# A change to a kernel

A Trainium2 kernel in raw Bass. Each change is traced through the code before it is run; then its result is given, and at the end why.

## The inputs

The reference program's inputs, by name, type and shape:

~~~text
x: float32 [1250, 512]
src: int32 [21250]
dst: int32 [21250]
edge_attr_128: float32 [21250, 128]
edge_attr_64: float32 [21250, 64]
L0_gnn_W_e: float32 [64, 512]
L0_gnn_b_e: float32 [512]
L0_gnn_W1: float32 [512, 1024]
L0_gnn_b1: float32 [1024]
L0_gnn_g1: float32 [1024]
L0_gnn_beta1: float32 [1024]
L0_gnn_W2: float32 [1024, 512]
L0_gnn_b2: float32 [512]
L0_gnn_g2: float32 [512]
L0_gnn_beta2: float32 [512]
L0_gnn_eps: float32 []
L1_gnn_W1: float32 [512, 640]
L1_gnn_b1: float32 [512]
L1_gnn_W2: float32 [512, 512]
L1_gnn_b2: float32 [512]
L1_gnn_W_ih: float32 [1536, 512]
L1_gnn_W_hh: float32 [1536, 512]
L1_gnn_b_ih: float32 [1536]
L1_gnn_b_hh: float32 [1536]
L1_gnn_gamma: float32 [512]
L1_gnn_beta: float32 [512]
L1_gnn_run_mean: float32 [512]
L1_gnn_run_var: float32 [512]
~~~

## The kernel

This version passes the check below. Parts that the changes do not touch are left out, as marked.

~~~python
from contextlib import ExitStack
import concourse.bass as bass
from concourse import mybir
F32 = mybir.dt.float32
F32R = mybir.dt.float32r
I32 = mybir.dt.int32
ALU = mybir.AluOpType
ACT = mybir.ActivationFunctionType
P = 128
N, E, D = 1250, 21250, 512
ED0, ED1 = 64, 128
H0 = 2 * D
EPS = 1e-5
KD = D // P
KH = H0 // P
GROUP = 12
TILES = -(-E // P)
GROUPS = -(-TILES // GROUP)
CHUNK = 4
CHUNKS = -(-TILES // CHUNK)
STEPS = -(-TILES // 2)
BLOCKS = -(-N // P)
RAW, ADD_BANKS, PLACE_BANKS, MSG, HOT, RING = 14, 2, 3, 6, 3, 3
SUM_LAG = 2
TURN_X = 3
BE_HI, BE_LO, WITH_BE = 64, 96, 97
COPY_AFTER, TURN_AFTER, ADD_AFTER = 0, 1, 1
FIN = 4
XB = 2
XQ = BLOCKS // XB
NODE_CHUNKS = [(0, 4 * P), (4 * P, 3 * P), (7 * P, N - 7 * P)]
COLS = {}
# ... lines 33 to 36 left out
NCOLS = sum(w for _, w in COLS.values())
KB = 1024
def rows_in(block):
    return min(P, N - block * P)
def blocks_of(q):
    at, w = NODE_CHUNKS[q]
    return range(at // P, -(-(at + w) // P))
def gnn_program(nc, x, src, dst, attr0, attr1, W_e, b_e, W1, W2, V1h, V1e, v_b1, V2, v_b2, Wg, cols, out):
    with ExitStack() as ctx:
        base = -(-nc.sbuf_base // 64) * 64
        A0 = base + 10 * KB + KB // 2
        B0 = A0 + 64 * KB
        def at(name, shape, dt, offset):
            return nc.alloc_sbuf_tensor_at(name, shape, dt, offset=offset)
        def sem(name):
            return ctx.enter_context(nc.semaphore(name))
        def psum(name, shape):
            return ctx.enter_context(nc.psum_tensor(name, shape, F32))
        small = [base]
        def keep(name, width, dt=F32, parts=P):
            t = at(name, [parts, width], dt, small[0])
            small[0] += -(-width * 4 // 64) * 64
            assert small[0] <= A0, name
            return t
        src_sb = keep("src_sb", TILES, I32)
# ... lines 62 to 85 left out
        def vec(name, k=0):
            return col[:, COLS[name][0] + k:COLS[name][0] + k + 1]
# ... lines 88 to 98 left out
        agg = [at("agg0", [P, KD, N], F32, B0 + 20 * KB), at("agg1", [P, KD, N], F32, B0)]
        raw = [[at(f"raw{L}_{i}", [P, RAW // 2, D], F32, offset) for i, offset in enumerate(halves)]
               for L, halves in enumerate(((A0, B0), (B0 + 80 * KB, B0 + 108 * KB)))]
        attr = [at("attr0_sb", [P, RING, CHUNK * P], F32, B0 + 42 * KB),
                at("attr1_sb", [P, RING, CHUNK * P], F32, A0 + 20 * KB)]
        attr_hl = at("attr_hl", [P, RING, CHUNK * P], F32R, B0 + 48 * KB)
        attr_hi = at("attr_hi", [P, RING, CHUNK * P], F32R, B0 + 32 * KB)
        attr_lo = at("attr_lo", [P, RING, CHUNK * P], F32R, B0 + 20 * KB)
        msg_hi = [at("msg_hi0", [P, MSG, D], F32R, B0 + 68 * KB), at("msg_hi1", [P, MSG, D], F32R, A0 + 40 * KB)]
        msg_whole = at("msg_whole", [P, MSG, D], F32, B0 + 68 * KB)
        msg_lo = [at("msg_lo0", [P, MSG, D], F32R, B0 + 80 * KB), at("msg_lo1", [P, MSG, D], F32R, B0 + 96 * KB)]
        hot = [at("hot0", [P, HOT, CHUNK, P], F32R, B0 + 92 * KB), at("hot1", [P, HOT, CHUNK, P], F32R, A0 + 34 * KB)]
        sums = [at("sums0", [P, 2, D], F32, B0 + 54 * KB), at("sums1", [P, 2, D], F32, A0 + 52 * KB)]
        lf_msg = [at("lf_msg0", [P, D], F32, B0 + 60 * KB), at("lf_msg1", [P, D], F32, B0 + 38 * KB)]
        lf_hot = [at("lf_hot0", [P, P], F32, B0 + 18 * KB), at("lf_hot1", [P, P], F32, B0 + 94 * KB)]
        We_raw = at("We_raw", [P, D], F32, B0 + 62 * KB)
        attr_1 = at("attr_1", [WITH_BE, RING, CHUNK * P], F32R, B0 + 104 * KB)
        We_hi = at("We_hi", [WITH_BE, D], F32R, B0 + 64 * KB)
        We_lh = at("We_lh", [P, D], F32R, B0 + 66 * KB)
        V1e_sb = at("V1e_sb", [P, D], F32, A0 + 28 * KB)
        V1e_hi = at("V1e_hi", [P, D], F32R, A0 + 30 * KB)
        V1e_lo = at("V1e_lo", [P, D], F32R, A0 + 26 * KB)
        h_hi = at("h_hi", [P, KD, N], F32R, B0)
        h_lo = at("h_lo", [P, KD, N], F32R, B0 + 20 * KB)
        s_hi = at("s_hi", [P, KH, N], F32R, B0 + 40 * KB)
        s_lo = at("s_lo", [P, KH, N], F32R, B0 + 80 * KB)
        pre = at("pre", [P, 2, N], F32, B0 + 120 * KB)
        y_t = at("y_t", [P, KD, N], F32, B0)
        rows = at("rows", [P, BLOCKS, D], F32, A0)
        V1h_raw = at("V1h_raw", [P, KD, D], F32, A0 + 20 * KB)
        V1h_hi = at("V1h_hi", [P, KD, D], F32R, B0 + 20 * KB)
        V1h_lo = at("V1h_lo", [P, KD, D], F32R, B0 + 28 * KB)
        x1_hi = at("x1_hi", [P, KD, N], F32R, B0 + 40 * KB)
        x1_lo = at("x1_lo", [P, KD, N], F32R, B0 + 60 * KB)
        table_sb = at("table_sb", [P, 2, D], F32, A0 + 56 * KB)
        vb1_bc = at("vb1_bc", [P, D], F32, B0 + 36 * KB)
        lnx = at("lnx", [P, 2, D], F32, B0 + 96 * KB)
        V2_raw = at("V2_raw", [P, KD, D], F32, A0 + 56 * KB)
        V2_hi = at("V2_hi", [P, KD, D], F32R, B0 + 100 * KB)
        V2_lo = at("V2_lo", [P, KD, D], F32R, B0 + 108 * KB)
        r_hi = at("r_hi", [P, KD, N], F32R, B0 + 80 * KB)
        r_lo = at("r_lo", [P, KD, N], F32R, B0)
        deg_r = at("deg_r", [P, N], F32R, B0 + 128 * KB)
        v_b2_raw = at("v_b2_raw", [2, D], F32, B0 + 38 * KB)
        m_hi = at("m_hi", [P, KD, N], F32R, A0 + 32 * KB)
        m_lo = [at(f"m_lo{q}", [P, KD, w], F32R, offset)
                for q, ((_, w), offset) in enumerate(zip(NODE_CHUNKS, (B0 + 32 * KB, A0 + 52 * KB, A0 + 58 * KB)))]
        Wg_raw = at("Wg_raw", [P, 2 * KD * 3 * P], F32, A0 + 20 * KB)
        Wg_hi = [at("Wg_hi0", [P, 2, KD, 3, P], F32R, B0 + 20 * KB), at("Wg_hi1", [P, 2, KD, 3, P], F32R, B0 + 8 * KB)]
        Wg_lo = [at("Wg_lo0", [P, 2, KD, 3, P], F32R, B0 + 116 * KB), at("Wg_lo1", [P, 2, KD, 3, P], F32R, B0 + 80 * KB)]
        Wh_raw = at("Wh_raw", [P, KD * 3 * P], F32, B0 + 122 * KB)
        g_r = at("g_r", [P, 2, 512], F32, B0)
        g_z = at("g_z", [P, 2, 512], F32, B0 + 4 * KB)
        g_n = at("g_n", [P, 512], F32, B0 + 112 * KB)
        g_d = at("g_d", [P, 512], F32, B0 + 114 * KB)
        bn_t = at("bn_t", [P, KD, N], F32, B0 + 92 * KB)
        g_h = at("g_h", [P, 512], F32, A0)
        g_b = at("g_b", [P, 512], F32, A0 + 2 * KB)
        fin = at("fin", [P, FIN, D], F32, A0 + 20 * KB)
        assert B0 + 128 * KB + 4 * N <= nc.sbuf_usable_end
        table_dram = nc.dram_tensor("table_dram", [N, D], F32).ap()
        tables = [x, table_dram]
        banks = psum("banks", [P, 8, 512])
        bank = [banks[:, b, :] for b in range(8)]
# ... lines 163 to 187 left out
        table_mm, table_ready = map(sem, ("table_mm", "table_ready"))
# ... lines 189 to 195 left out
        dve_step = sem("dve_step")
        (add_mm, added, relued, low, hot_ready, summed, window_copied, window_turned, window_added,
         attr_high, attr_split) = ([sem(f"{n}{L}") for L in range(2)] for n in (
             "add_mm", "added", "relued", "low", "hot_ready", "summed", "window_copied", "window_turned",
             "window_added", "attr_high", "attr_split"))
        placed, primed = ([sem(f"{n}{L}") for L in range(2)] for n in ("placed", "primed"))
        gathered = [sem(f"gathered{i}") for i in range(RAW)]
        attr_in = [[sem(f"attr_in{L}_{i}") for i in range(RING)] for L in range(2)]
        lf_free, lf_idx_ready, lf_gathered, lf_attr_in, lf_mm, lf_msg_steps, lf_hot_ready, lf_summed, lf_copied, lf_turned, lf_added = (
            [sem(f"{n}{L}") for L in range(2)] for n in (
                "lf_free", "lf_idx_ready", "lf_gathered", "lf_attr_in", "lf_mm", "lf_msg_steps", "lf_hot_ready",
                "lf_summed", "lf_copied", "lf_turned", "lf_added"))
        attr_dram, attr_parts = [attr0, attr1], [ED0, ED1]
        left_value = any_left[0:1, 0:1]
        def wait(engine, semaphore, value):
            if not isinstance(value, int) or value > 0:
                engine.wait_ge(semaphore, value)
        def wait_gathered(engine, L, t):
            before = L * len(range(t % RAW, TILES, RAW))
            engine.wait_ge(gathered[t % RAW], (before + t // RAW + 1) * 16)
        def odd(t):
            return t % 2 == 1
        def rows_of(L, t):
            slot = t % RAW
            return raw[L][slot * 2 // RAW][:, slot % (RAW // 2), :]
        def whole(L, t):
            return L == 0 and t % 4 == 3
        def lows(L, tiles):
            return len([t for t in range(tiles) if not whole(L, t)])
        def step_tiles(j):
            return range(2 * j, min(TILES, 2 * j + 2))
        def edge_bank(t):
            i = t // 2
            return place_bank[i % PLACE_BANKS] if odd(t) else add_bank[i % ADD_BANKS]
        def last_step(g):
            return (min(TILES, (g + 1) * GROUP) - 1) // 2
        def chunk_tiles(c):
            return range(c * CHUNK, min(TILES, (c + 1) * CHUNK))
        def chunk_done(c):
            return chunk_tiles(c).stop
        def feature_major(b):
            return b[:, :].rearrange("p (k n) -> p k n", k=KD)
        block = ctx.enter_context(nc.Block())
        @block.sync
        def _(sp):
            def load_chunk(L, c):
                parts = attr_parts[L]
                wait(sp, attr_split[L], c - RING + 1)
                for h in range(P // parts):
                    sp.dma_start(attr[L][h * parts:(h + 1) * parts, c % RING, :],
                                 attr_dram[L][:, c * CHUNK * P:(c + 1) * CHUNK * P]
                                 ).then_inc(attr_in[L][c % RING], 16)
            def load_leftover_attr(L):
                sp.wait_ge(flag_ready, 1)
                left = sp.value_load(left_value, min_val=0, max_val=1)
                with sp.If(left > 0):
                    with sp.Fori(0, TILES) as t:
                        sp.wait_ge(lf_free[L], t + 1)
                        sp.dma_start(attr[L][0:attr_parts[L], 0, 0:P],
                                     attr_dram[L][:, bass.ds(t * P, P)]).then_inc(lf_attr_in[L], 16)
                    sp.wait_ge(agg_done[L], 1)
            by_block = x.rearrange("(t p) d -> p t d", p=P)
            sp.dma_start(src_sb[:, :], src[:, 0:TILES]).then_inc(src_in, 16)
            for c in range(RING):
                load_chunk(0, c)
# ... lines 261 to 276 left out
            sp.dma_start(V1e_sb[:, :], V1e).then_inc(v1e_in, 16)
            sp.dma_start(vb1_bc[:, :], v_b1.partition_broadcast(P)).then_inc(rows_in_done, 16)
            sp.dma_start(v_b2_raw[:, :], v_b2.partition_broadcast(2)).then_inc(vb2_in, 16)
            for b in range(BLOCKS):
                sp.wait_ge(table_ready, b + 1)
# ... lines 282 to 289 left out
            for c in range(RING, CHUNKS):
                load_chunk(1, c)
                if c == 3 * RING:
                    for i in range(2):
                        sp.wait_ge(table_out[i], 16 * (BLOCKS // 2))
                k = c - 3 * RING
                if 0 <= k < KD:
                    sp.dma_start(V2_raw[:, k, :], V2[k * P:(k + 1) * P, :]).then_inc(v2_in, 16)
            load_leftover_attr(1)
            sp.wait_ge(agg_done[1], 1)
            for m in range(KD):
                if m:
                    sp.wait_ge(wg_split, m)
                part = slice(0, (1 if m == 0 else 2) * KD * 3 * P)
                sp.dma_start(Wg_raw[:, part], Wg[m][:, part]).then_inc(wg_in, 16)
            for b in range(BLOCKS):
# ... lines 306 to 308 left out
            for i in range(FIN):
                sp.wait_ge(fin_out[i], 16 * len(range(i, BLOCKS, FIN)))
        @block.gpsimd
        def _(pool):
            def in_register(name, value):
                pool.reg_mov(counts[name], pool.to_reg(value))
                return counts[name]
            counts = {name: pool.alloc_register(f"count_{name}") for name in ("one", "other")}
            def wait_table(L):
                if L == 0:
                    pool.wait_ge(src_in, 16)
                else:
                    for i in range(2):
                        pool.wait_ge(table_out[i], 16 * (BLOCKS // 2))
            def gather(L, t):
                if L == 1:
                    wait_table(1)
                elif t == 2:
                    pool.wait_ge(attr_in[0][0], 32)
                if t >= RAW and odd(t):
                    pool.wait_ge(placed[L], (t - RAW) // 2 + 1)
                elif t >= RAW:
                    pool.wait_ge(low[L], lows(L, t - RAW + 1))
                pool.indirect_dma_start(rows_of(L, t), None, tables[L],
                                        bass.IndirectOffsetOnAxis(ap=src_sb[:, t:t + 1], axis=0)
                                        ).then_inc(gathered[t % RAW], 16)
            def gather_leftover(L):
                pool.wait_ge(flag_ready, 1)
                left = pool.value_load(left_value, min_val=0, max_val=1)
                with pool.If(left > 0):
                    with pool.Fori(0, TILES) as t:
                        pool.wait_ge(lf_free[L], t + 1)
                        nc.gpsimd.tensor_copy(lf_idx[:, :], src_sb[:, bass.ds(t, 1)]).then_inc(lf_idx_ready[L], 1)
                        copied = in_register("one", t + 1)
                        wait_table(L)
                        pool.wait_ge(lf_idx_ready[L], copied)
                        pool.indirect_dma_start(rows_of(L, RAW // 2), None, tables[L],
                                                bass.IndirectOffsetOnAxis(ap=lf_idx[:, :], axis=0)
                                                ).then_inc(lf_gathered[L], 16)
            def rstd(n, slot):
                pool.wait_ge(var_ready, n)
                nc.gpsimd.tensor_tensor(moments[:, slot * 4 + 2:slot * 4 + 3], moments[:, slot * 4 + 1:slot * 4 + 2],
                                        minus_half[:, 0:1], ALU.pow).then_inc(rstd_ready, 1)
# ... lines 352 to 355 left out
            nc.gpsimd.memset(v_b2_hl[:, :].bitcast(F32), 0.0).then_inc(pool_consts, 1)
            pool.wait_ge(pool_consts, 5)
            nc.gpsimd.affine_select(out=ident[:, :], in_=ident[:, :], compare_op=ALU.not_equal, fill=1.0, base=0,
                                    pattern=[[-1, P]], channel_multiplier=1).then_inc(pool_consts, 1)
            pool.wait_ge(src_in, 16)
            n = 0
            for L in range(2):
# ... lines 363 to 365 left out
                if L == 0:
                    for c in range(KH + KD):
                        n += 1
                        rstd(n, c % 2)
                else:
                    n += 1
                    pool.wait_ge(var_ready, n)
                    nc.gpsimd.tensor_tensor(bn_scale[:, :], bn_scale[:, :], minus_half[:, :],
                                            ALU.pow).then_inc(rstd_ready, 1)
                for b in range(BLOCKS):
                    n += 1
                    rstd(n, b % 2)
                if L == 0:
                    pool.wait_ge(back_turned, BLOCKS)
                    for k in range(KD):
                        nc.gpsimd.memset(agg[1][:, k, :], 0.0).then_inc(agg_zero, 1)
                    nc.gpsimd.memset(deg_r[:, :].bitcast(F32), 0.0).then_inc(agg_zero, 1)
        @block.tensor
        def _(pe):
            def product(acc, terms, start=True, stop=True):
                passes = [(a, b) for a_hi, a_lo, b_hi, b_lo in terms for a, b in ((a_hi, b_hi), (a_hi, b_lo), (a_lo, b_hi))]
                for i, (a, b) in enumerate(passes):
                    mm = nc.tensor.matmul(acc, a, b, start=start and i == 0,
                                          stop=stop and i == len(passes) - 1)
                return mm
            def keep_busy(turns):
                for _ in range(turns):
                    nc.tensor.transpose(bank[3][:, 0:P], ident[:, :], ident[:, :])
            def edge_product(L, t):
                i, c, ks = t // 2, t // CHUNK, slice(t % CHUNK * P, (t % CHUNK + 1) * P)
                if t % CHUNK == 0:
                    pe.wait_ge(attr_split[L], c + 1)
                if odd(t):
                    pe.wait_ge(placed[L], i + 1)
                else:
                    wait(pe, added[L], i - ADD_BANKS + 1)
                if L == 0:
                    passes = [(attr_1[:, c % RING, ks], We_hi[:, :]), (attr_hl[:, c % RING, ks], We_lh[:, :])]
                else:
                    hi, lo = attr_hi[:, c % RING, ks], attr_lo[:, c % RING, ks]
                    passes = [(hi, V1e_hi[:, :]), (hi, V1e_lo[:, :]), (lo, V1e_hi[:, :])]
                for n, (features, W) in enumerate(passes):
                    mm = nc.tensor.matmul(edge_bank(t), features, W, start=n == 0 and not odd(t),
                                          stop=n == len(passes) - 1, skip_group_check=odd(t))
                mm.then_inc(add_mm[L], 1)
            def prime(L):
                anything = (We_hi[0:1, :], x1_hi[0:1, 0, 0:D])[L]
                for b in place_bank:
                    mm = nc.tensor.matmul(b, ones_row[:, :], anything, start=True, stop=True)
                mm.then_inc(primed[L], 1)
                if L == 0:
                    keep_busy(12)
            def sum_product(L, t):
                g, c = t // GROUP, t // CHUNK
                start, stop = t % GROUP == 0, t % GROUP == GROUP - 1 or t == TILES - 1
                if whole(L, t):
                    pe.wait_ge(relued[L], t + 1)
                else:
                    pe.wait_ge(low[L], lows(L, t + 1))
                if t % CHUNK == 0:
                    pe.wait_ge(hot_ready[L], c + 1)
                if start:
                    wait(pe, window_added[L], g - 1)
                acc, h = sum_bank[g % 2], hot[L][:, c % HOT, t % CHUNK, :]
                if whole(L, t):
                    mm = nc.tensor.matmul(acc, h.bitcast(F32), msg_whole[:, t % MSG, :], start=start, stop=stop)
                else:
                    nc.tensor.matmul(acc, h, msg_hi[L][:, t % MSG, :], start=start, stop=False)
                    mm = nc.tensor.matmul(acc, h, msg_lo[L][:, t % MSG, :], start=False, stop=stop)
                if L == 1 and t == chunk_tiles(c).stop - 1:
                    mm = degrees(c)
                mm.then_inc(summed[L], 1)
            def degrees(c):
                tiles = chunk_tiles(c)
                g = tiles.start // GROUP
                if tiles.start % GROUP == 0:
                    wait(pe, degree_added, g)
                for t in tiles:
                    stop = t % GROUP == GROUP - 1 or t == TILES - 1
                    mm = nc.tensor.matmul(degree_bank[0:2, 0:P], ones_r[:, :], hot[1][:, c % HOT, t % CHUNK, :],
                                          start=t % GROUP == 0, stop=stop)
                return mm
            def turn_window(L, g):
                pe.wait_ge(window_copied[L], g + 1)
                for k in range(KD):
                    tr = nc.tensor.transpose(sum_bank[g % 2][:, k * P:(k + 1) * P], sums[L][:, g % 2, k * P:(k + 1) * P],
                                             ident[:, :])
                tr.then_inc(window_turned[L], 1)
            def turn_x(b):
                pe.wait_ge(x_in_done[b // XB], 16)
                if b == 0:
                    pe.wait_ge(base_copied, 1)
                else:
                    pe.wait_ge(agg_start, b)
                for k in range(KD):
                    tr = nc.tensor.transpose(start_bank[:, k * P:(k + 1) * P], x_in[:, b, k * P:(k + 1) * P], ident[:, :])
                tr.then_inc(x_turned, 1)
            def edges(L):
                prime(L)
                for j in range(STEPS + SUM_LAG + TURN_AFTER):
                    if j < STEPS:
                        for t in step_tiles(j):
                            edge_product(L, t)
                    if L == 0 and j == TURN_X + BLOCKS + 1:
                        pe.wait_ge(left_ready, 1)
                        pe.wait_ge(agg_start, BLOCKS)
                        nc.tensor.matmul(misc[0:1, 16:17], left_n[:, 0:1], ones[:, 0:1], start=True,
                                         stop=True).then_inc(left_counted, 1)
                    if 0 <= j - SUM_LAG < STEPS:
                        for t in step_tiles(j - SUM_LAG):
                            sum_product(L, t)
                    if L == 0 and 0 <= j - TURN_X < BLOCKS:
                        turn_x(j - TURN_X)
                    for g in range(GROUPS):
                        if last_step(g) + SUM_LAG + TURN_AFTER == j:
                            turn_window(L, g)
            def leftover(L):
                pe.wait_ge(flag_ready, 1)
                left = pe.value_load(left_value, min_val=0, max_val=1)
                with pe.If(left > 0):
                    K, W = attr_parts[L], (We_raw, V1e_sb)[L]
                    with pe.Fori(0, TILES) as t:
# ... lines 488 to 490 left out
                        if L == 0:
                            mm = nc.tensor.matmul(lf_bank[:, :], ones[BE_HI:BE_HI + 1, :], be_raw[BE_HI:BE_HI + 1, :],
                                                  start=False, stop=True)
                        mm.then_inc(lf_mm[L], 1)
                        for b in range(BLOCKS):
                            pe.wait_ge(lf_hot_ready[L], t * BLOCKS + b + 1)
                            mm = nc.tensor.matmul(sum_bank[0][:, :], lf_hot[L][:, :], lf_msg[L][:, :], start=True, stop=True)
                            if L == 1:
                                mm = nc.tensor.matmul(degree_bank[0:2, 0:P], ones[:, 0:2], lf_hot[L][:, :], start=True, stop=True)
                            mm.then_inc(lf_summed[L], 1)
                            pe.wait_ge(lf_copied[L], t * BLOCKS + b + 1)
                            for k in range(KD):
# ... lines 503 to 506 left out
            def first_product(L, q, acc, terms, start):
                for k, term in enumerate(terms):
                    pe.wait_ge(agg_low[L], q * KD + k + 1)
                    mm = product(acc, [term], start=start and k == 0, stop=k == len(terms) - 1)
                return mm
# ... lines 512 to 523 left out
                def terms(m, q, chunks):
                    ms, (a, w) = slice(m * P, (m + 1) * P), NODE_CHUNKS[q]
                    return [(W_hi[:, k, ms], W_lo[:, k, ms], X_hi[:, k, a:a + w], X_lo[:, k, a:a + w]) for k in chunks]
# ... lines 527 to 585 left out
            def gate(m, q, source, g):
                a, w = NODE_CHUNKS[q]
                X_hi = (m_hi, x1_hi)[source][:, :, a:a + w]
                X_lo = m_lo[q][:, :, :] if source == 0 else x1_lo[:, :, a:a + w]
                return [(Wg_hi[m % 2][:, source, k, g, :], Wg_lo[m % 2][:, source, k, g, :],
                         X_hi[:, k, :], X_lo[:, k, :]) for k in range(KD)]
# ... lines 592 to 598 left out
            for m in range(KD):
                ms = slice(m * P, (m + 1) * P)
                pe.wait_ge(v2_split, m + 1)
                for q, (a, w) in enumerate(NODE_CHUNKS):
# ... lines 603 to 609 left out
                    mm = first_product(1, q, acc, terms, False) if m == 0 else product(acc, terms, start=False)
                    mm.then_inc(m_mm, 1)
                    n += 1
            def turn_back(blocks):
                for b in blocks:
                    r = rows_in(b)
                    if b >= 8:
                        pe.wait_ge(fin_ready, b - 3)
                    for k in range(KD):
                        tr = nc.tensor.transpose(last_bank[b][0:r, k * P:(k + 1) * P], bn_t[:, k, b * P:b * P + r], ident[:, :])
                    tr.then_inc(fin_turned, 1)
# ... lines 621 to 659 left out
        def _(act):
            def copy(to, of):
                return nc.scalar.activation(to, of, ACT.Copy)
            def copy_window(L, g):
                act.wait_ge(summed[L], min(TILES, (g + 1) * GROUP))
                if g >= 2:
                    act.wait_ge(window_turned[L], g - 1)
                copy(sums[L][:, g % 2, :], sum_bank[g % 2]).then_inc(window_copied[L], 1)
            def high_features(L, c):
                act.wait_ge(attr_in[L][c % RING], (c // RING + 1) * (32, 16)[L])
                if c >= RING:
                    act.wait_ge(add_mm[L], chunk_done(c - RING))
                copy((attr_hl, attr_hi)[L][:, c % RING, :], attr[L][:, c % RING, :]).then_inc(attr_high[L], 1)
                if L == 0:
                    copy(attr_1[0:ED0, c % RING, :], attr[0][0:ED0, c % RING, :]).then_inc(attr_high[0], 1)
            def place(L, t):
                i = t // 2
                wait_gathered(act, L, t)
                if i == 0:
                    act.wait_ge(primed[L], 1)
                elif i >= PLACE_BANKS:
                    last = t - 2 * PLACE_BANKS
                    if whole(L, last):
                        act.wait_ge(relued[L], last + 1)
                    else:
                        act.wait_ge(low[L], lows(L, last + 1))
                copy(edge_bank(t), rows_of(L, t)).then_inc(placed[L], 1)
            def message_high(L, t):
                if odd(t):
                    act.wait_ge(add_mm[L], t + 1)
                else:
                    act.wait_ge(added[L], t // 2 + 1)
                wait(act, summed[L], t - MSG + 1)
                to = msg_whole if whole(L, t) else msg_hi[L]
                nc.scalar.activation(to[:, t % MSG, :], edge_bank(t) if odd(t) else rows_of(L, t),
                                     ACT.Relu).then_inc(relued[L], 1)
            def start_sums(b):
                r = rows_in(b)
                act.wait_ge(x_turned, b + 1)
                if b == 0:
                    act.wait_ge(eps_ready, 1)
                nc.scalar.activation(agg[0][:, :, b * P:b * P + r], feature_major(start_bank)[:, :, 0:r], ACT.Identity,
                                     scale=one_eps[:, 0:1]).then_inc(agg_start, 1)
            def edges(L):
                if L == 1:
                    act.wait_ge(table_mm, BLOCKS)
                for c in range(2):
                    high_features(L, c)
                place(L, 1)
                for j in range(STEPS + SUM_LAG + COPY_AFTER):
                    if 0 < j <= STEPS and 2 * j - 1 < TILES:
                        message_high(L, 2 * j - 1)
                    if 2 * j + 3 < TILES:
                        place(L, 2 * j + 3)
                    if 2 * j < TILES:
                        message_high(L, 2 * j)
                    if L == 0 and 0 <= j - TURN_X < BLOCKS:
                        start_sums(j - TURN_X)
                    if odd(j) and 2 <= (j + 3) // 2 < CHUNKS:
                        high_features(L, (j + 3) // 2)
                    for g in range(GROUPS):
                        if last_step(g) + SUM_LAG + COPY_AFTER == j:
                            copy_window(L, g)
            def high_of_sums(L, hi):
                act.wait_ge(agg_done[L], 1)
                for a, w in NODE_CHUNKS:
                    for k in range(KD):
                        copy(hi[:, k, a:a + w], agg[L][:, k, a:a + w]).then_inc(agg_high[L], 1)
            act.dma_start(dst_i[:, :], dst).then_inc(dst_in, 16)
            for h in range(2):
                act.dma_start(We_raw[h * ED0:(h + 1) * ED0, :], W_e).then_inc(we_in, 16)
            act.dma_start(be_raw[BE_HI:WITH_BE, :], b_e.partition_broadcast(WITH_BE - BE_HI)).then_inc(we_in, 16)
            act.dma_start(col[:, :], cols).then_inc(cols_in, 16)
            edges(0)
            high_of_sums(0, h_hi)
            def silu(c):
                act.wait_ge(bn_ready, c + 1)
                to = pre[:, c % 2, :] if c < KH else y_t[:, c - KH, :]
                at4 = 4 * (c % 2)
                for a, w in NODE_CHUNKS if c == KH + KD - 1 else [(0, N)]:
                    nc.scalar.activation(to[:, a:a + w], pre[:, c % 2, a:a + w], ACT.Silu, scale=moments[:, at4 + 2:at4 + 3],
                                         bias=moments[:, at4 + 3:at4 + 4]).then_inc(silu_done, 1)
            n = 0
            for c in range(KH + KD):
                if c == KH:
                    silu(c - 1)
                for q, (a, w) in enumerate(NODE_CHUNKS):
                    act.wait_ge(mlp_mm, n + 1)
                    if c >= 2 and q == 0:
                        act.wait_ge(s_split, min(c - 1, KH))
                        act.wait_ge(silu_done, c - 1)
                    nc.scalar.activation(pre[:, c % 2, a:a + w], bank[2 + n % 6][:, 0:w], ACT.Identity,
                                         bias=vec("b1", c) if c < KH else vec("b2", c - KH)).then_inc(mlp_out, 1)
                    n += 1
                    if q == 0 and c not in (0, KH):
# ... lines 755 to 769 left out
            def last_norm(blocks):
                for b in blocks:
                    r, at4 = rows_in(b), 4 * (b % 2)
                    act.wait_ge(fin_bias, b + 1)
                    if b >= FIN:
                        act.wait_ge(fin_out[b % FIN], 16 * (b // FIN))
                    nc.scalar.activation(fin[0:r, b % FIN, :], last_bank[b][0:r, :], ACT.Identity,
                                         scale=moments[0:r, at4 + 2:at4 + 3],
                                         bias=moments[0:r, at4 + 3:at4 + 4]).then_inc(fin_ready, 1)
# ... lines 779 to 800 left out
        def _(dve):
            steps = [0]
            def link(ins):
                steps[0] += 1
                ins.then_inc(dve_step, 1)
                dve.wait_ge(dve_step, steps[0])
            def low_part(to, value, high):
                return nc.vector.tensor_tensor(to, value, high.bitcast(F32), ALU.subtract)
            def split(hi, lo, raw):
                link(nc.vector.tensor_copy(hi, raw))
                return low_part(lo, raw, hi)
            def count_left():
                link(nc.vector.tensor_scalar(dst_left[:, :], in_window[:, :], 0.0, None, ALU.is_lt))
                link(nc.vector.scalar_tensor_tensor(dst_left[:, :], in_window[:, :], float(P - 1), dst_left[:, :],
                                                    ALU.is_gt, ALU.add))
                link(nc.vector.scalar_tensor_tensor(dst_left[:, :], dst_f[:, :], 0.0, dst_left[:, :], ALU.is_ge, ALU.mult))
                link(nc.vector.tensor_reduce(left_n[:, 0:1], dst_left[:, :], mybir.AxisListType.X, ALU.add))
                link(nc.vector.scalar_tensor_tensor(dst_left[:, :], dst_f[:, :], 1.0, dst_left[:, :], ALU.add, ALU.mult))
                link(nc.vector.tensor_scalar(dst_left[:, :], dst_left[:, :], -1.0, None, ALU.add))
                nc.vector.nop().then_inc(left_ready, 1)
            def left_flag():
                dve.wait_ge(left_counted, 1)
                nc.vector.tensor_scalar(any_left[0:1, :], misc[0:1, 16:17], 0.0, None, ALU.is_gt).then_inc(flag_ready, 1)
            dve.wait_ge(dst_in, 16)
            nc.vector.tensor_copy(dst_f[:, :], dst_i[:, :]).then_inc(dst_ready, 1)
# ... lines 826 to 837 left out
            link(split(be_hi[be, :], be_lo[be, :], be_raw[be, :]))
            link(nc.vector.tensor_scalar(be_lo[be, :], be_lo[be, :], ident[be, BE_LO:BE_LO + 1], None, ALU.mult))
            nc.vector.scalar_tensor_tensor(We_hi[be, :], be_hi[be, :].bitcast(F32), ident[be, BE_HI:BE_HI + 1], be_lo[be, :],
                                           ALU.mult, ALU.add).then_inc(we_split, 1)
            dve.wait_ge(cols_in, 16)
            nc.vector.tensor_scalar(one_eps[:, :], vec("eps"), 1.0, None, ALU.add).then_inc(eps_ready, 1)
            dve.wait_ge(base_ready, 1)
            nc.vector.tensor_scalar(base_sb[:, :], misc[:, 0:GROUPS], float(N - P), None, ALU.min).then_inc(base_copied, 1)
            dve.wait_ge(base_copied, 1)
            for g in range(GROUPS):
                ts = slice(g * GROUP, min(TILES, (g + 1) * GROUP))
                i = nc.vector.tensor_scalar(in_window[:, ts], dst_f[:, ts], base_sb[:, g:g + 1], None, ALU.subtract)
            link(i)
            link(nc.vector.tensor_copy(base_i[:, :], base_sb[:, :]))
            def low_features(L, c):
                dve.wait_ge(attr_high[L], (c + 1) * (2, 1)[L])
                s = c % RING
                if L == 0:
                    i = low_part(attr_hl[ED0:P, s, :], attr[0][ED0:P, s, :], attr_hl[ED0:P, s, :])
                else:
                    i = low_part(attr_lo[:, s, :], attr[1][:, s, :], attr_hi[:, s, :])
                i.then_inc(attr_split[L], 1)
            def one_hots(L, c):
                if c >= HOT:
                    dve.wait_ge(summed[L], chunk_done(c - HOT))
                tiles = chunk_tiles(c)
                nodes = iota_f[:, :].unsqueeze(1).broadcast_to([P, len(tiles), P])
                own = in_window[:, tiles.start:tiles.stop].unsqueeze(2).broadcast_to([P, len(tiles), P])
                nc.vector.tensor_tensor(hot[L][:, c % HOT, 0:len(tiles), :], nodes, own, ALU.is_equal).then_inc(hot_ready[L], 1)
            def low_message(L, t):
                dve.wait_ge(relued[L], t + 1)
                nc.vector.scalar_tensor_tensor(msg_lo[L][:, t % MSG, :], edge_bank(t) if odd(t) else rows_of(L, t), 0.0,
                                               msg_hi[L][:, t % MSG, :].bitcast(F32), ALU.max,
                                               ALU.subtract).then_inc(low[L], 1)
            def add_product(L, t):
                wait_gathered(dve, L, t)
                dve.wait_ge(add_mm[L], t + 1)
                nc.vector.tensor_tensor(rows_of(L, t), edge_bank(t), rows_of(L, t),
                                        ALU.add).then_inc(added[L], 1)
            def add_window(L, g):
                first_node = dve.value_load(base_i[0:1, g:g + 1], min_val=0, max_val=N - P)
                if g == 0 and L == 0:
                    dve.wait_ge(agg_start, BLOCKS)
                elif g == 0:
                    dve.wait_ge(agg_zero, KD + 1)
                dve.wait_ge(window_turned[L], g + 1)
                if g:
                    dve.wait_ge(window_added[L], g)
                here = agg[L][:, :, bass.ds(first_node, P)]
                nc.vector.tensor_tensor(here, feature_major(sum_bank[g % 2]), here, ALU.add).then_inc(window_added[L], 1)
                if L == 1:
                    if g:
                        dve.wait_ge(degree_added, g)
                    here = deg_r[0:2, bass.ds(first_node, P)]
                    nc.vector.tensor_tensor(here, degree_bank[0:2, 0:P], here.bitcast(F32), ALU.add).then_inc(degree_added, 1)
            def add_step(L, g):
                step = last_step(g) + SUM_LAG + ADD_AFTER
                return max(step, TURN_X + BLOCKS) if L == 0 and g == 0 else step
            W1_FIRST = 2
            def split_w1(m):
                ms = slice(m * P, (m + 1) * P)
                split(W1_hi[:, :, ms], W1_lo[:, :, ms], W1_raw[:, :, ms]).then_inc(w1_split, 1)
            def split_w2(k):
                split(W2_hi[:, k, :], W2_lo[:, k, :], W2_raw[:, k, :]).then_inc(w2_split, 1)
            def split_v2(m):
                ms = slice(m * P, (m + 1) * P)
                split(V2_hi[:, :, ms], V2_lo[:, :, ms], V2_raw[:, :, ms]).then_inc(v2_split, 1)
            def split_wh():
                dve.wait_ge(wh_in, 16)
                wh = [t[:, 1, :, :, :].rearrange("p k g n -> p (k g n)") for t in (Wg_hi[0], Wg_lo[0])]
                split(*wh, Wh_raw[:, :]).then_inc(wh_split, 1)
            def edges(L):
                for c in range(2):
                    low_features(L, c)
                one_hots(L, 0)
                if L == 1:
                    split_wh()
                for j in range(STEPS + SUM_LAG + ADD_AFTER + 1):
                    if j < STEPS:
                        add_product(L, 2 * j)
                    for t in (2 * j - 2, 2 * j - 1):
                        if 0 <= t < TILES and not whole(L, t):
                            low_message(L, t)
                    if not odd(j) and 2 <= (j + 2) // 2 < CHUNKS:
                        low_features(L, (j + 2) // 2)
                    if odd(j) and (j + 1) // 2 < CHUNKS:
                        one_hots(L, (j + 1) // 2)
                    if L == 0 and j == 6:
                        count_left()
                    if L == 0 and j == TURN_X + BLOCKS + 3:
                        left_flag()
                    for g in range(GROUPS):
                        if add_step(L, g) == j:
                            add_window(L, g)
                    if L == 0 and j == STEPS:
                        dve.wait_ge(w1_in, 16 * KD)
                        for m in range(W1_FIRST):
                            split_w1(m)
                leftover(L)
            def leftover(L):
                dve.wait_ge(flag_ready, 1)
                left = dve.value_load(left_value, min_val=0, max_val=1)
                with dve.If(left > 0):
# ... lines 941 to 944 left out
                    with dve.Fori(0, TILES) as t:
                        dve.wait_ge(lf_gathered[L], t * 16 + 16)
                        dve.wait_ge(lf_mm[L], t + 1)
                        nc.vector.tensor_copy(lf_dst[:, :], dst_left[:, bass.ds(t, 1)]).then_inc(lf_msg_steps[L], 1)
                        nc.vector.tensor_tensor(lf_msg[L][:, :], lf_bank[:, :], rows_of(L, RAW // 2),
                                                ALU.add).then_inc(lf_msg_steps[L], 1)
                        dve.wait_ge(lf_msg_steps[L], t * 3 + 2)
                        nc.vector.tensor_scalar(lf_msg[L][:, :], lf_msg[L][:, :], 0.0, None,
                                                ALU.max).then_inc(lf_msg_steps[L], 1)
                        dve.wait_ge(lf_msg_steps[L], t * 3 + 3)
# ... lines 955 to 974 left out
            def low_of_sums(L, hi, lo):
                for q, (a, w) in enumerate(NODE_CHUNKS):
                    for k in range(KD):
                        dve.wait_ge(agg_high[L], q * KD + k + 1)
                        low_part(lo[:, k, a:a + w], agg[L][:, k, a:a + w], hi[:, k, a:a + w]).then_inc(agg_low[L], 1)
            def add_stats(slot, parts, q, value):
                at = slot * 18 + q * 6
                return nc.vector.bn_stats(stats[0:parts, at:at + 6], value)
            def variance(slot, parts, n):
                link(nc.vector.bn_aggr(moments[0:parts, slot * 4:slot * 4 + 2], stats[0:parts, slot * 18:slot * 18 + 6 * n]))
                at4 = slot * 4 + 1
                nc.vector.tensor_scalar(moments[0:parts, at4:at4 + 1], moments[0:parts, at4:at4 + 1], EPS, None,
                                        ALU.add).then_inc(var_ready, 1)
# ... lines 988 to 990 left out
            def rstd_now():
                rstds[0] += 1
                dve.wait_ge(rstd_ready, rstds[0])
            def node_stats(c, q):
                a, w = NODE_CHUNKS[q]
                dve.wait_ge(mlp_out, 3 * c + q + 1)
                return add_stats(c % 2, P, q, pre[:, c % 2, a:a + w])
            def split_hidden(c):
                dve.wait_ge(silu_done, c + 1)
                split(s_hi[:, c, :], s_lo[:, c, :], pre[:, c % 2, :]).then_inc(s_split, 1)
            for c in range(KH + KD):
# ... lines 1002 to 1028 left out
                if c == KH + 1:
# ... lines 1030 to 1035 left out
                    nc.vector.scalar_tensor_tensor(v_b2_hl[0:2, :], v_b2_hl[0:2, :].bitcast(F32), ident[0:2, 0:1], v_b2_raw[:, :],
                                                   ALU.mult, ALU.add).then_inc(vb2_split, 1)
            def normalize(to, parts, slot):
                rstd_now()
                return nc.vector.tensor_scalar(to, lnx[0:parts, slot, :], moments[0:parts, slot * 4:slot * 4 + 1],
                                               moments[0:parts, slot * 4 + 2:slot * 4 + 3], ALU.subtract, ALU.mult)
# ... lines 1042 to 1078 left out
            def split_gates(m):
                dve.wait_ge(wg_in, 16 * (m + 1))
                parts = 1 if m == 0 else 2
                flat = (t[:, 0:parts, :, :, :].rearrange("p a k g n -> p (a k g n)") for t in (Wg_hi[m % 2], Wg_lo[m % 2]))
                split(*flat, Wg_raw[:, 0:parts * KD * 3 * P]).then_inc(wg_split, 1)
# ... lines 1084 to 1094 left out
            at_var = COLS["run_var"][0]
            nc.vector.tensor_scalar(bn_scale[:, :], col[:, at_var:at_var + KD], EPS, None, ALU.add).then_inc(var_ready, 1)
            rstd_now()
            a = {name: COLS[name][0] for name in ("gamma", "beta", "run_mean")}
# ... lines 1099 to 1102 left out
                def last_bias(b):
                    r, at4 = rows_in(b), 4 * (b % 2)
                    rstd_now()
                    nc.vector.scalar_tensor_tensor(moments[0:r, at4 + 3:at4 + 4], moments[0:r, at4:at4 + 1], -1.0,
                                                   moments[0:r, at4 + 2:at4 + 3], ALU.mult, ALU.mult).then_inc(fin_bias, 1)
# ... lines 1108 to 1143 left out
def kernel(**inputs):
# ... lines 1145 to 1148 left out
    def by_tile(index, fill, tiles=TILES):
        full = np.full(tiles * P, fill, index.dtype)
        full[:E] = index
        return full.reshape(tiles, P).T
    def turned(attr):
        full = np.zeros((attr.shape[1], (TILES + CHUNK) * P), attr.dtype)
        full[:, :E] = attr.T
        return full
# ... lines 1157 to 1183 left out
    args = [nc.dram_tensor(k, v.shape, mybir.dt.from_np(v.dtype), kind="ExternalInput").ap() for k, v in arrays.items()]
    args.append(nc.dram_tensor("out", (N, D), F32, kind="ExternalOutput").ap())
# ... lines 1186 to 1189 left out
~~~

## The check

Each version is built for the chip and then run in the instruction-level simulator with its race detector on. The run must end, and the outputs must be finite and agree with the reference within bounds. A version can fail by a data race, a semaphore race, a deadlock, NaN or inf, wrong values, a read of memory that it has not written, or a refusal by the build. The simulator fills memory that was never written with NaN and refuses most reads of bytes that still belong to an earlier tile.

## Change 1, to the kernel above

~~~diff
--- before.py
+++ after.py
@@ -13,6 +13,7 @@
 EPS = 1e-5
 KD = D // P
 KH = H0 // P
+HEAD = 4
 GROUP = 12
 TILES = -(-E // P)
 GROUPS = -(-TILES // GROUP)
@@ -131,7 +132,7 @@
         x1_hi = at("x1_hi", [P, KD, N], F32R, B0 + 40 * KB)
         x1_lo = at("x1_lo", [P, KD, N], F32R, B0 + 60 * KB)
         table_sb = at("table_sb", [P, 2, D], F32, A0 + 56 * KB)
-        vb1_bc = at("vb1_bc", [P, D], F32, B0 + 36 * KB)
+        vb1_bc = at("vb1_bc", [P, D], F32, B0 + 38 * KB)
         lnx = at("lnx", [P, 2, D], F32, B0 + 96 * KB)
         V2_raw = at("V2_raw", [P, KD, D], F32, A0 + 56 * KB)
         V2_hi = at("V2_hi", [P, KD, D], F32R, B0 + 100 * KB)
@@ -139,7 +140,7 @@
         r_hi = at("r_hi", [P, KD, N], F32R, B0 + 80 * KB)
         r_lo = at("r_lo", [P, KD, N], F32R, B0)
         deg_r = at("deg_r", [P, N], F32R, B0 + 128 * KB)
-        v_b2_raw = at("v_b2_raw", [2, D], F32, B0 + 38 * KB)
+        v_b2_raw = at("v_b2_raw", [2, D], F32, B0 + 36 * KB)
         m_hi = at("m_hi", [P, KD, N], F32R, A0 + 32 * KB)
         m_lo = [at(f"m_lo{q}", [P, KD, w], F32R, offset)
                 for q, ((_, w), offset) in enumerate(zip(NODE_CHUNKS, (B0 + 32 * KB, A0 + 52 * KB, A0 + 58 * KB)))]
@@ -211,10 +212,16 @@
             if not isinstance(value, int) or value > 0:
                 engine.wait_ge(semaphore, value)
         def wait_gathered(engine, L, t):
-            before = L * len(range(t % RAW, TILES, RAW))
+            before = L * (len(range(t % RAW, TILES, RAW)) + (t % RAW == 0))
             engine.wait_ge(gathered[t % RAW], (before + t // RAW + 1) * 16)
         def odd(t):
             return t % 2 == 1
+        def in_place(L, t):
+            return odd(t) and not (L == 1 and t < HEAD)
+        def nth_placed(L, t):
+            return len([u for u in range(t + 1) if in_place(L, u)])
+        def nth_added(L, t):
+            return len([u for u in range(t + 1) if not in_place(L, u)])
         def rows_of(L, t):
             slot = t % RAW
             return raw[L][slot * 2 // RAW][:, slot % (RAW // 2), :]
@@ -325,8 +332,10 @@
                     wait_table(1)
                 elif t == 2:
                     pool.wait_ge(attr_in[0][0], 32)
-                if t >= RAW and odd(t):
-                    pool.wait_ge(placed[L], (t - RAW) // 2 + 1)
+                if L == 1 and t == 0:
+                    pool.wait_ge(gathered[0], 16 * (len(range(0, TILES, RAW)) + 1))
+                if t >= RAW and in_place(L, t - RAW):
+                    pool.wait_ge(placed[L], nth_placed(L, t - RAW))
                 elif t >= RAW:
                     pool.wait_ge(low[L], lows(L, t - RAW + 1))
                 pool.indirect_dma_start(rows_of(L, t), None, tables[L],
@@ -380,6 +389,9 @@
                     for k in range(KD):
                         nc.gpsimd.memset(agg[1][:, k, :], 0.0).then_inc(agg_zero, 1)
                     nc.gpsimd.memset(deg_r[:, :].bitcast(F32), 0.0).then_inc(agg_zero, 1)
+                    pool.indirect_dma_start(rows_of(1, 0), None, tables[0],
+                                            bass.IndirectOffsetOnAxis(ap=src_sb[:, 0:1], axis=0)
+                                            ).then_inc(gathered[0], 16)
         @block.tensor
         def _(pe):
             def product(acc, terms, start=True, stop=True):
@@ -395,18 +407,18 @@
                 i, c, ks = t // 2, t // CHUNK, slice(t % CHUNK * P, (t % CHUNK + 1) * P)
                 if t % CHUNK == 0:
                     pe.wait_ge(attr_split[L], c + 1)
-                if odd(t):
-                    pe.wait_ge(placed[L], i + 1)
-                else:
-                    wait(pe, added[L], i - ADD_BANKS + 1)
+                if in_place(L, t):
+                    pe.wait_ge(placed[L], nth_placed(L, t))
+                elif not odd(t) and i >= ADD_BANKS:
+                    pe.wait_ge(added[L], nth_added(L, t - 2 * ADD_BANKS))
                 if L == 0:
                     passes = [(attr_1[:, c % RING, ks], We_hi[:, :]), (attr_hl[:, c % RING, ks], We_lh[:, :])]
                 else:
                     hi, lo = attr_hi[:, c % RING, ks], attr_lo[:, c % RING, ks]
                     passes = [(hi, V1e_hi[:, :]), (hi, V1e_lo[:, :]), (lo, V1e_hi[:, :])]
                 for n, (features, W) in enumerate(passes):
-                    mm = nc.tensor.matmul(edge_bank(t), features, W, start=n == 0 and not odd(t),
-                                          stop=n == len(passes) - 1, skip_group_check=odd(t))
+                    mm = nc.tensor.matmul(edge_bank(t), features, W, start=n == 0 and not in_place(L, t),
+                                          stop=n == len(passes) - 1, skip_group_check=in_place(L, t))
                 mm.then_inc(add_mm[L], 1)
             def prime(L):
                 anything = (We_hi[0:1, :], x1_hi[0:1, 0, 0:D])[L]
@@ -675,9 +687,9 @@
             def place(L, t):
                 i = t // 2
                 wait_gathered(act, L, t)
-                if i == 0:
+                if nth_placed(L, t) == 1:
                     act.wait_ge(primed[L], 1)
-                elif i >= PLACE_BANKS:
+                if i >= PLACE_BANKS:
                     last = t - 2 * PLACE_BANKS
                     if whole(L, last):
                         act.wait_ge(relued[L], last + 1)
@@ -685,13 +697,13 @@
                         act.wait_ge(low[L], lows(L, last + 1))
                 copy(edge_bank(t), rows_of(L, t)).then_inc(placed[L], 1)
             def message_high(L, t):
-                if odd(t):
+                if in_place(L, t):
                     act.wait_ge(add_mm[L], t + 1)
                 else:
-                    act.wait_ge(added[L], t // 2 + 1)
+                    act.wait_ge(added[L], nth_added(L, t))
                 wait(act, summed[L], t - MSG + 1)
                 to = msg_whole if whole(L, t) else msg_hi[L]
-                nc.scalar.activation(to[:, t % MSG, :], edge_bank(t) if odd(t) else rows_of(L, t),
+                nc.scalar.activation(to[:, t % MSG, :], edge_bank(t) if in_place(L, t) else rows_of(L, t),
                                      ACT.Relu).then_inc(relued[L], 1)
             def start_sums(b):
                 r = rows_in(b)
@@ -703,19 +715,21 @@
             def edges(L):
                 if L == 1:
                     act.wait_ge(table_mm, BLOCKS)
-                for c in range(2):
+                ahead = (2, RING)[L]
+                for c in range(ahead):
                     high_features(L, c)
-                place(L, 1)
+                if in_place(L, 1):
+                    place(L, 1)
                 for j in range(STEPS + SUM_LAG + COPY_AFTER):
                     if 0 < j <= STEPS and 2 * j - 1 < TILES:
                         message_high(L, 2 * j - 1)
-                    if 2 * j + 3 < TILES:
+                    if 2 * j + 3 < TILES and in_place(L, 2 * j + 3):
                         place(L, 2 * j + 3)
                     if 2 * j < TILES:
                         message_high(L, 2 * j)
                     if L == 0 and 0 <= j - TURN_X < BLOCKS:
                         start_sums(j - TURN_X)
-                    if odd(j) and 2 <= (j + 3) // 2 < CHUNKS:
+                    if odd(j) and ahead <= (j + 3) // 2 < CHUNKS:
                         high_features(L, (j + 3) // 2)
                     for g in range(GROUPS):
                         if last_step(g) + SUM_LAG + COPY_AFTER == j:
@@ -866,7 +880,7 @@
                 nc.vector.tensor_tensor(hot[L][:, c % HOT, 0:len(tiles), :], nodes, own, ALU.is_equal).then_inc(hot_ready[L], 1)
             def low_message(L, t):
                 dve.wait_ge(relued[L], t + 1)
-                nc.vector.scalar_tensor_tensor(msg_lo[L][:, t % MSG, :], edge_bank(t) if odd(t) else rows_of(L, t), 0.0,
+                nc.vector.scalar_tensor_tensor(msg_lo[L][:, t % MSG, :], edge_bank(t) if in_place(L, t) else rows_of(L, t), 0.0,
                                                msg_hi[L][:, t % MSG, :].bitcast(F32), ALU.max,
                                                ALU.subtract).then_inc(low[L], 1)
             def add_product(L, t):
@@ -907,20 +921,24 @@
                 wh = [t[:, 1, :, :, :].rearrange("p k g n -> p (k g n)") for t in (Wg_hi[0], Wg_lo[0])]
                 split(*wh, Wh_raw[:, :]).then_inc(wh_split, 1)
             def edges(L):
-                for c in range(2):
+                ahead = (2, RING)[L]
+                for c in range(ahead):
                     low_features(L, c)
-                one_hots(L, 0)
+                for c in range(ahead if L else 1):
+                    one_hots(L, c)
                 if L == 1:
                     split_wh()
                 for j in range(STEPS + SUM_LAG + ADD_AFTER + 1):
                     if j < STEPS:
                         add_product(L, 2 * j)
+                        if 2 * j + 1 < TILES and not in_place(L, 2 * j + 1):
+                            add_product(L, 2 * j + 1)
                     for t in (2 * j - 2, 2 * j - 1):
                         if 0 <= t < TILES and not whole(L, t):
                             low_message(L, t)
-                    if not odd(j) and 2 <= (j + 2) // 2 < CHUNKS:
+                    if not odd(j) and ahead <= (j + 2) // 2 < CHUNKS:
                         low_features(L, (j + 2) // 2)
-                    if odd(j) and (j + 1) // 2 < CHUNKS:
+                    if odd(j) and (ahead if L else 1) <= (j + 1) // 2 < CHUNKS:
                         one_hots(L, (j + 1) // 2)
                     if L == 0 and j == 6:
                         count_left()
~~~

### Trace

1. Hunks in order.
- `HEAD = 4`, a constant.
- `vb1_bc` moves B0+36K to B0+38K, and `v_b2_raw` moves B0+38K to B0+36K.
- `wait_gathered` adds one to `before` for slot 0 in L=1. `in_place`, `nth_placed` and `nth_added` are new.
- `gather`: new wait on `gathered[0]` before (1,0), and slot reuse is split by `in_place(L, t - RAW)`.
- Pool: an extra indirect gather into `rows_of(1, 0)` after the memsets.
- PE `edge_product`: waits by count, and `start` is True for tiles 1 and 3 of L=1.
- ACT: `place`, `message_high`, and three chunks of `high_features` ahead in L=1.
- DVE: `low_message` source, three chunks of `low_features` and `one_hots` ahead, and `add_product` for odd head tiles.

2. Sizes. TILES = 167, CHUNKS = 42, STEPS = 84. Slot 0 of the 14 raw slots holds tiles 0, 14, ..., 154 in L=0, which is 12 gathers, so `gathered[0]` ends at 192. The extra gather brings 208. `gather(1, 0)` waits for 16*(12+1) = 208 and brings 224. `wait_gathered(1, 0)` asks (13+0+1)*16 = 224. Tile 14 asks 240, and tile 14's gather brings 240. Slot 1 has tiles 1..155, 12 gathers, and tile 1 of L=1 asks 13*16 = 208 with no extra. Counts agree.

3. Could the extra increment satisfy a wait of L=0? Slot 0 carries only even tiles, and their wait is DVE's, at most 192. The extra gather is issued after `pool.wait_ge(back_turned, BLOCKS)`, which follows the whole MLP, and so every L=0 edge wait. The two slot-0 writes, extra and real, are ordered by the full 208, as the Trainium skill's DMA page requires for a dependent DMA. No semaphore race.

4. Does the extra gather overwrite something live? `rows_of(1, 0)` is B0+80K..82K. Printed tenants: `msg_lo0` (80K..92K, L=0), `s_lo` (80K..120K), `r_hi` and `Wg_lo1` (later). `x1_lo` at B0+60K holds 20000 bytes and ends below 80K; `lnx` starts at 96K. `s_lo` is read by PE in the second-layer products; back turns need every chunk of `y_t`, so they come after those products on PE, whose matmuls complete in program order. `back_turned` thus covers the last reader. Its source `x` and indices `src_sb` are loaded (`src_in` waited). Allocations at lines 88 to 98 are left out and are not guessed at.

5. The swap of `vb1_bc` and `v_b2_raw`. ACT now writes `attr_hi` slot 2 (B0+36K..38K) right after `table_mm >= BLOCKS`, when a bias read of the last table block might still run. With `vb1_bc` at 38K..40K the slot touches, of these two, only `v_b2_raw`, last read by DVE at `c == KH + 1`, long before. Is the load of `vb1_bc` at the new place safe? `h_lo` ends at 20480+20000 = 40480 bytes, so both places overlap its chunk 3. The two DMAs are issued consecutively with no wait between, and each place was already loaded at that point. `vb1_bc` is wider in partitions than the old tenant, but the matmul readers of `h_lo` take all partitions. `x1_hi` starts at 40K. `lf_msg1` at 38K is written only in the L=1 leftover, after the table. Closed on the printed lines; the waits at 261 to 276 are left out.

6. Other early slots. `attr_lo` slot 2 is B0+24K..26K, inside `V1h_hi` (20K..28K); DVE writes it after `attr_high[1] >= 3`, which follows ACT's `table_mm` wait, so PE's reads have ended. `hot1` slots 1 and 2 are A0+36K..40K; `rows`, `V1h_raw`, the `V1e` buffers, `msg_hi1` and `table_sb` are elsewhere, and `m_hi` comes later. `split_wh` writes B0+26K..32K and B0+122K..128K, clear of `attr_lo` (ends 26K) and `attr_hi` (starts 32K). `Wh_raw` is the buffer at 122K for that unchanged split.

7. Loop bounds of the chunks, L=1. ACT: 0, 1, 2 first; j=3 gives (3+3)//2 = 3. j=1 gives 2, now skipped. DVE low: j=4 gives 3. One-hots: j=5 gives 3, waiting `summed[1] >= 4`, reached by PE at j=3. No chunk is missed or doubled. L=0: `ahead` is 2 and one-hots start at 1, as before. Chunk 2 needs `attr_in[1][2]`; SP's later loop begins at RING, so it is loaded ahead, in left-out lines.

8. Counts, L=1. `added` order on DVE: tiles 0,1,2,3,4,6,8. `nth_added`: 1,2,3,4,5,6,7. PE tile 4 waits 1 (tile 0, same bank), tile 6 waits 3 (tile 2), tile 8 waits 5 (tile 4). `placed` order on ACT: 5,7,9, giving 1,2,3; PE tile 5 waits 1, tile 7 waits 2. For L=0, `nth_added(0, t-4)` = i-1 and `nth_placed(0, t)` = i+1, the old values.

9. Place banks. Tile 1 uses `place_bank[0]`, tile 3 `[1]`, tile 5 `[2]`. Prime writes all three on PE, then tiles 1 and 3 write with `start=True`. Could that leave has-written bits clear for tile 7, which must add onto ACT's copy? By the Trainium skill's PSUM page the first matmul clears the bank's bits and sets those it writes; the output is 128 by 512, the whole bank, so all stay set. Tile 7's `start=False` adds.

10. Bank order. `place(1, 7)`: last = 1, waits `low[1] >= 2`. Tile 1's bank is read by DVE's `add_product(1, 1)`, then `added` 2, ACT's relu, `relued` 2, then low 2. So the read ended. `place(1, 9)`: low >= 4 covers tile 3. `place(1, 5)` has `nth_placed == 1` and waits `primed`; later places follow it on ACT. No bank conflict.

11. Raw slot reuse. `gather(1, 15)`: tile 1 not in place, waits low >= 2, after both DVE's and ACT's reads of the rows. `gather(1, 17)` waits low >= 4. `gather(1, 19)`: tile 5, placed >= 1. A middle trip, t=100: low >= 87, tile 86. The last, t=166: tile 152, low >= 153. DVE's own write then read of rows 1 and 3 is ordered through `relued`.

12. Deadlock over the first trips. PE j=0: tiles 0, 1 without bank waits; DVE adds 0, 1. PE j=1: 2, 3. ACT j=1: relu 1 (added 2), place 5, relu 2 (added 3). DVE j=1: add 2, add 3, low 0, 1. PE j=2: tile 4 (added 1), tile 5 (placed 1), sums 0, 1. ACT j=2: relu 3 (added 4), place 7 (low 2), relu 4 (added 5). DVE j=2: add 4 (add_mm 5), low 2, 3. Every wait is met by earlier work. At the end, t=166 is even and its odd neighbour does not exist; j=83 and j=84 are as before.

13. Legality: `add_product` on an odd tile reads one PSUM and one SBUF input on DVE, fp32 to SBUF, the same form as even tiles. The extra gather has the form of the others, with its semaphore raised by 16.

14. Weighing. No fault is found in the counts, banks or reuse. The riskiest access is the early gather into B0+80K, closed by `pool.wait_ge(back_turned, BLOCKS)` and by the 208 wait before the real gather; next is `vb1_bc` at its new place. What remains open is only buffers and waits in left-out lines. The forecast is a pass.

Verdict before the run: it passes the check (chance of passing: 86 in 100).

### Result

The version passed the check. It also gave the right result on a Trainium2 chip.

## Why change 1 passed

A near version failed with a data race:

~~~text
RaceCondition: Single-core race (core 0)
WRITE(attr_hi_94) without proper synchronization with prior op READ(vb1_bc_129) which is DVE instruction #579, but this WRITE is only synchronized with DVE instructions through #578.
Prior Instruction I-11086 : DVE TensorTensor wait:S[table_out0]>=64 out=[dt.float32@table_sb_128_set:[[1024, 128], [1, 512]]] in=[dt.float32@banks_set+2048:[[4096, 128], [1, 512]], dt.float32@vb1_bc_129_set:[[512, 128], [1, 512]]] op=AluOpType.add  update:S[table_ready]++1
[cut]
~~~

From that version to this one:

~~~diff
--- before.py
+++ after.py
@@ -133,5 +133,5 @@
         x1_lo = at("x1_lo", [P, KD, N], F32R, B0 + 60 * KB)
         table_sb = at("table_sb", [P, 2, D], F32, A0 + 56 * KB)
-        vb1_bc = at("vb1_bc", [P, D], F32, B0 + 36 * KB)
+        vb1_bc = at("vb1_bc", [P, D], F32, B0 + 38 * KB)
         lnx = at("lnx", [P, 2, D], F32, B0 + 96 * KB)
         V2_raw = at("V2_raw", [P, KD, D], F32, A0 + 56 * KB)
@@ -141,5 +141,5 @@
         r_lo = at("r_lo", [P, KD, N], F32R, B0)
         deg_r = at("deg_r", [P, N], F32R, B0 + 128 * KB)
-        v_b2_raw = at("v_b2_raw", [2, D], F32, B0 + 38 * KB)
+        v_b2_raw = at("v_b2_raw", [2, D], F32, B0 + 36 * KB)
         m_hi = at("m_hi", [P, KD, N], F32R, A0 + 32 * KB)
         m_lo = [at(f"m_lo{q}", [P, KD, w], F32R, offset)
~~~

The place most easily broken is the third chunk of `high_features(1, c)`, which now runs before the first step. It writes `attr_hi` slot 2, at B0+36K to B0+38K, and on ACT only `act.wait_ge(table_mm, BLOCKS)` and the `attr_in` wait stand before it. `table_mm` counts PE's table products, not DVE's later bias add.

In the near version `vb1_bc` lay at B0 + 36 * KB. The message names exactly that pair: the write of `attr_hi` against DVE's TensorTensor I-11086, which reads `vb1_bc` and increments `table_ready`; the write is ordered only through DVE instruction #578, the read is #579. The line `vb1_bc = at("vb1_bc", [P, D], F32, B0 + 38 * KB)` takes the bias out of `attr_hi`, which ends at B0+38K. `v_b2_raw`, now under slot 2, has its printed read at `c == KH + 1`, before the table.

In the kernel before the change the same two tensors overlapped, but slot 2 was first written at j = 1, after `message_high(L, 0)` had waited on `added[1]`. DVE reaches that increment only after its table adds, so the read was already ordered. The deciding rule, that a write by one engine over bytes that an instruction of another engine reads needs a wait reaching the last reader, comes from the message and the code.

The trace in hindsight. The forecast was right. Step 5 decided it: it named `attr_hi` slot 2, the `table_mm` wait and the pending bias read before the result was known. Step 12 recounts: the sums of tiles 0 and 1 at PE's j=2 wait for `low[1]` at 1 and 2, reached at DVE's j=1, and ACT's relu of tile 4 waits for DVE's add of tile 4, whose product PE issues at j=2. Step 8's counts recount: added 1 to 7 for tiles 0, 1, 2, 3, 4, 6, 8. Step 2's 208 and 224 recount too. Steps 4, 5 and 7 rested partly on left-out lines: other tenants near B0+80K, the waits before the `vb1_bc` load, and the load of chunk 2. The pass settles those for the simulator, and the chip run gave the right result.

To carry over. When work is hoisted to the start of a phase in a kernel with hand-placed buffers, list the old tenants of each newly early slot and check that the remaining wait covers their last reader, including a reader on another engine than the one whose semaphore is awaited.
